# A change to a kernel

A Trainium2 kernel in raw Bass. Each change is traced through the code before it is run; then its result is given, and at the end why.

## The inputs

The reference program's inputs, by name, type and shape:

~~~text
L0_attn_x: float32 [8, 1024, 128]
L0_attn_Wq: float32 [128, 1024]
L0_attn_Wk: float32 [128, 1024]
L0_attn_Wv: float32 [128, 1024]
L0_attn_Wb: float32 [128, 8]
L0_attn_Wa: float32 [128, 8]
L0_attn_A_log: float32 [8]
L0_attn_dt_bias: float32 [8]
L0_attn_Wg: float32 [128, 1024]
L0_attn_o_norm_w: float32 [128]
L0_attn_Wo: float32 [1024, 128]
L0_attn_W_fc: float32 [128, 512]
L0_attn_W_proj: float32 [512, 128]
L0_ffn_gate_w: float32 [8, 128]
L0_ffn_expert_w: float32 [8, 128, 128]
L0_ffn_expert_b: float32 [8, 128]
L0_ffn_combine_w: float32 [128, 128]
~~~

## The kernel

This version passes the check below. Parts that the changes do not touch are left out, as marked.

~~~python
from contextlib import ExitStack
import concourse.bass as bass
from concourse import mybir
ALU = mybir.AluOpType
ACT = mybir.ActivationFunctionType
AX = mybir.AxisListType
F32 = mybir.dt.float32
F16 = mybir.dt.float16
P = 128
H = 8
HD = H * P
BANK = 512
HH = H // 2
GRP = 4
BLK = 16
ESC = 1024.0
LN_EPS, RMS_EPS = 1e-5, 1e-6
# ... lines 18 to 25 left out
def wait(eng, sem, value):
    if not isinstance(value, int) or value > 0:
        eng.wait_ge(sem, value)
def delta_moe(nc, x, Wq, Wk, Wv, Wb, Wa, A_log, dt_bias, Wg, o_norm_w, Wo, W_fc, W_proj,
              gate_w, expert_w, expert_b, combine_w, out, dram):
    B, S_LEN, D = x.shape
    T = B * S_LEN // P
    CH = S_LEN // P
    NG = T // GRP
    DFF = W_fc.shape[1]
    NF = DFF // P
    NE = gate_w.shape[0]
# ... lines 38 to 40 left out
    out_t = out.rearrange("b s d -> (b s) d")
    y_d, hT_d, xp_d, al_d, ce_d, x1_d, tT_d = (dram[k] for k in ("y", "hT", "xp", "al", "ce", "x1", "tT"))
    with ExitStack() as ctx:
        def sb(name, shape, dt=F32):
            return ctx.enter_context(nc.sbuf_tensor(name, shape, dt))
        sems = {}
        def sem(name):
            if name not in sems:
                sems[name] = nc.alloc_semaphore(name=name)
            return sems[name]
# ... lines 51 to 54 left out
        bank = [ctx.enter_context(nc.psum_tensor(f"bank{i}", [P, BANK], F32)) for i in range(8)]
        ident = sb("ident", [P, P])
# ... lines 57 to 59 left out
        mhalf = sb("mhalf", [P, 64])
# ... lines 61 to 68 left out
        W_ARENA = 28 * HD
        arena = sb("arena", [P, W_ARENA])
        with ExitStack() as c1:
# ... lines 72 to 93 left out
            def _(sp):
# ... lines 95 to 120 left out
            def _(pool):
# ... lines 122 to 178 left out
            def _(dve):
                v = nc.vector
                cnt = [0]
                def link(ins):
                    cnt[0] += 1
                    ins.then_inc(sem("v1"), 1)
                    dve.wait_ge(sem("v1"), cnt[0])
# ... lines 186 to 263 left out
            def _(act):
# ... lines 265 to 267 left out
                def z_group(g, k):
# ... lines 269 to 274 left out
                    a.copy(z[:, bass.ds(g * GRP, GRP), :].rearrange("p t k -> p (t k)"),
                           bank[4 + k][:, 0:GRP * 2 * H]).then_inc(sem("z_ready"), 1)
# ... lines 277 to 289 left out
            def _(pe):
# ... lines 291 to 318 left out
        with ExitStack() as c2:
# ... lines 320 to 347 left out
            hT = c2.enter_context(nc.sbuf_tensor("hT", [P, 2, P], F32))
# ... lines 349 to 362 left out
            hh = lambda a, f: a[:, f * BANK:(f + 1) * BANK]
# ... lines 364 to 395 left out
            def _(sp):
# ... lines 397 to 400 left out
                def body(tau, p):
                    a, c = tau + 1, tau - 1
                    if isinstance(tau, int) and tau == -1:
                        load_h(0, 0)
                    if live("a", tau):
                        wait(sp, sem("scan"), a)
                        sp.dma_start(alb[:], al_d[bass.ds(a * H, H)].rearrange("(o h) i -> o (h i)", o=1)
                                     .broadcast_to([P, HD])).then_inc(sem("al_in"), 16)
                        if not isinstance(tau, int) or a + 1 < T:
                            load_h(a + 1, p)
                    if live("c", tau):
                        wait(sp, sem("xp_ready"), c)
                        wait(sp, made("GT"), at("GT", c - 1, 1))
                        sp.dma_start(hTc[:], hT_d[bass.ds(c, 1)].rearrange("a p i -> p (a i)")).then_inc(sem("hTc_in"), 16)
                        sp.dma_start(yt[:], y_d[bass.ds(c, 1)].rearrange("a p i -> p (a i)")).then_inc(sem("y_in"), 16)
                        sp.wait_ge(sem("xp_ready"), c + 1)
                        sp.dma_start(xp_d[bass.ds(c, 1)].rearrange("a p i -> p (a i)"), xpt[:]).then_inc(sem("xp_out"), 16)
# ... lines 418 to 424 left out
                sp.wait_ge(sem("xp_out"), 16 * T)
            @bB.tensor
            def _(pe):
                mm = nc.tensor.matmul
                def heads(name, tau, f, t, lhs, rhs):
                    claim(pe, name, tau, f)
                    for j in range(HH):
                        h = f * HH + j
                        ins = mm(ps(name, f)[:, j * P:j * P + P], lhs(h), rhs(h), start=(j == 0), stop=(j == HH - 1),
                                 skip_group_check=True)
# ... lines 435 to 437 left out
                def project(name, tau, f, w, lhs):
                    claim(pe, name, tau, f)
                    mm(ps(name, f), lhs, hh(w, f), start=True, stop=True).then_inc(made(name), 1)
# ... lines 441 to 454 left out
                def body(tau, p):
# ... lines 456 to 475 left out
                    for n in range(BLK - 1):
                        if Bs:
# ... lines 478 to 482 left out
                            mm(SUB[:, 0:P], ident16[:], identp8[:].rearrange("p h c -> p (h c)"), start=True, stop=False,
                               skip_group_check=True)
                            for h in range(H):
                                rhs = identp[:] if n == 0 else Tp[:, h, :]
                                ins = mm(SUB[:, h * BLK:(h + 1) * BLK], col(Nbd)(h), rhs, start=False, stop=(h == H - 1),
                                         skip_group_check=True)
# ... lines 489 to 494 left out
                        elif C and n < 4:
                            pe.wait_ge(read("D"), at("D", c, f))
# ... lines 497 to 516 left out
                    for lv in range(3):
                        if Bs:
                            for f in range(2):
                                if lv == 0:
                                    pe.wait_ge(sem("Nhi"), upto(b, f))
                                else:
                                    pe.wait_ge(read(f"T{lv - 1}"), at(f"T{lv - 1}", b, f))
# ... lines 524 to 535 left out
                        if Bs:
                            for f in range(2):
                                pe.wait_ge(read(f"X{lv}"), at(f"X{lv}", b, f))
# ... lines 539 to 542 left out
                    if Bs:
                        pe.wait_ge(sem("Nlo"), b + 1)
                        for f in range(2):
# ... lines 546 to 549 left out
                            mm(o, ident16[:], ident4[:].rearrange("p h c -> p (h c)"), start=False, stop=False,
                               skip_group_check=True)
# ... lines 552 to 571 left out
            def _(act):
                a_ = nc.scalar
                def body(tau, p):
# ... lines 575 to 577 left out
                    def take(name, t, f, dst, func=ACT.Copy, scale=1.0):
                        act.wait_ge(made(name), at(name, t, f))
                        a_.activation(hh(dst, f), ps(name, f), func, scale=scale).then_inc(read(name), 1)
                    if Bs:
                        for f in range(2):
# ... lines 583 to 585 left out
                            a_.copy(hh(Nhi, f), hh(N32, f)).then_inc(sem("Nhi"), 1)
# ... lines 587 to 591 left out
                    for n in range(BLK - 1):
                        if Bs:
                            act.wait_ge(sem("sub_made"), (BLK - 1) * b + n + 1)
                            a_.copy(Tp[:].rearrange("p h c -> p (h c)"), SUB[:, 0:P]).then_inc(sem("sub"), 1)
# ... lines 596 to 639 left out
            def _(dve):
                v = nc.vector
                def body(tau, p):
# ... lines 643 to 648 left out
                    if Bs:
                        for f in range(2):
                            dve.wait_ge(made("G"), at("G", b, f))
                            dve.wait_ge(sem("Ebn"), b + 1)
                            v.tensor_tensor(hh(N32, f), ps("G", f), hh(N32, f), ALU.mult).then_inc(read("G"), 1)
                        for f in range(2):
                            dve.wait_ge(made("QK"), at("QK", b, f))
                            wait(dve, made("PD"), at("PD", b - 2, f))
                            v.tensor_tensor(hh(Pm[p], f), ps("QK", f), hh(Eb, f), ALU.mult).then_inc(read("QK"), 1)
                    if C:
                        wait(dve, read("SU"), at("SU", c - 1, 1))
                        v.tensor_copy(cur[:], tab[:, bass.ds(c, 1), :].rearrange("p a k -> p (a k)")).then_inc(sem("cur"), 1)
                        dve.wait_ge(sem("cur"), c + 1)
                        for f in range(2):
                            dve.wait_ge(made("KS"), at("KS", c, f))
                            wait(dve, made("D"), at("D", c - 1, f))
# ... lines 665 to 671 left out
                    for n in range(BLK - 1):
                        f = n % 2
                        if A and n == 2:
                            dve.wait_ge(sem("ksq"), a + 1)
                            wait(dve, sem("rk"), a)
                            v.tensor_reduce(ksum[:], hv(sq), AX.X, ALU.add).then_inc(sem("ksum"), 1)
# ... lines 678 to 693 left out
                        elif A and n == 10:
# ... lines 695 to 699 left out
                            v.tensor_tensor_scan(Eb, alb[:], bI[:], 0.0, ALU.mult, ALU.add).then_inc(sem("scan"), 1)
                        elif C and n == 12:
                            dve.wait_ge(sem("osq"), c + 1)
                            v.tensor_reduce(osum[:], hv(osq), AX.X, ALU.add).then_inc(sem("osum"), 1)
                        elif A and n == 13:
                            dve.wait_ge(sem("qsq"), a + 1)
                            v.tensor_reduce(qsum[:], hv(sq), AX.X, ALU.add).then_inc(sem("qsum"), 1)
                            dve.wait_ge(sem("qsum"), a + 1)
                            v.tensor_scalar(ssq[:, bass.ds(a, 1), :].rearrange("p a h -> p (a h)"), qsum[:], RMS_EPS, None,
                                            ALU.add).then_inc(sem("ssq_ready"), 1)
                    if Bs:
                        dve.wait_ge(sem("sub"), (BLK - 1) * (b + 1))
                        wait(dve, made("E"), at("E", b - 1, 1))
                        v.tensor_tensor(Tm.rearrange("p (h g c) -> p h g c", h=H, c=BLK),
                                        Tp[:].rearrange("p h (a c) -> p h a c", a=1).broadcast_to([P, H, P // BLK, BLK]),
                                        maskbd[:].rearrange("p (a g c) -> p a g c", a=1, c=BLK).broadcast_to([P, H, P // BLK, BLK]),
                                        ALU.mult).then_inc(sem("Tbd"), 1)
                    for lv in range(3):
                        if Bs:
                            for f in range(2):
                                dve.wait_ge(made(f"X{lv}"), at(f"X{lv}", b, f))
# ... lines 721 to 724 left out
                                v.tensor_tensor(h4(hh(Xm, f)), h4(ps(f"X{lv}", f)), bcm(mask[lv]), ALU.mult
                                                ).then_inc(read(f"X{lv}"), 1)
# ... lines 727 to 730 left out
                    if C:
# ... lines 732 to 734 left out
                        v.tensor_tensor(xpt[:], AUX[:, 0:P], yt[:], ALU.add).then_inc(sem("xp_ready"), 1)
                    if Bs:
                        for f in range(2):
                            dve.wait_ge(made("C"), at("C", b, f))
                            wait(dve, made("D"), at("D", b - 1, f))
                            v.scalar_tensor_tensor(hh(UF, f), ps("C", f), 1.0 / ESC, hh(Um, f), ALU.mult, ALU.add
# ... lines 741 to 743 left out
            def _(pool):
                g = nc.gpsimd
                bch = lambda cols: cols.rearrange("p (h a) -> p h a", a=1).broadcast_to([P, H, P])
                def body(tau, p):
# ... lines 748 to 750 left out
                    if Bs:
                        pool.wait_ge(sem("Nhi"), upto(b, 1))
                        wait(pool, sem("sub_made"), (BLK - 1) * b)
                        g.tensor_tensor(hv(Nbd), hv(Nhi), maskbd[:].rearrange("p (a c) -> p a c", a=1).broadcast_to([P, H, P]),
                                        ALU.mult).then_inc(sem("Nbd"), 1)
                        g.tensor_tensor(Nlo, N32, Nhi, ALU.subtract).then_inc(sem("Nlo"), 1)
                    if A:
# ... lines 758 to 762 left out
                        g.tensor_tensor(hv(bI[:]), ident[:].rearrange("p (a c) -> p a c", a=1).broadcast_to([P, H, P]),
                                        bch(tab[:, bass.ds(a, 1), 0:H].rearrange("p a h -> p (a h)")), ALU.mult
                                        ).then_inc(sem("bI"), 1)
                        pool.wait_ge(sem("ksum"), a + 1)
                        g.tensor_tensor(ksum[:], ksum[:], keps[:], ALU.add).then_inc(sem("kpe"), 1)
                        pool.wait_ge(sem("kpe"), a + 1)
                        g.tensor_tensor(rk[:], ksum[:], mhalf[:, 0:H], ALU.pow).then_inc(sem("rk"), 1)
# ... lines 770 to 776 left out
                    if A:
# ... lines 778 to 781 left out
                        g.tensor_tensor(N32, bI[:], Eb, ALU.subtract).then_inc(sem("Ebn"), 1)
                        wait(pool, made("SU"), at("SU", a - 2, 1))
                        pool.wait_ge(sem("kh"), a + 1)
                        g.tensor_tensor(hv(kw[q]), hv(kbuf), hv(Eb)[:, :, P - 1:P].broadcast_to([P, H, P]), ALU.mult
                                        ).then_inc(sem("kw"), 1)
                    if C:
# ... lines 788 to 792 left out
                        step(g.tensor_tensor(o[:, 0, :], ssq[:, bass.ds(c, 1), :].rearrange("p a h -> p (a h)"),
                                             mhalf[:, 0:H], ALU.pow), 1)
# ... lines 795 to 797 left out
                        pool.wait_ge(sem("osum"), c + 1)
                        step(g.tensor_tensor(o[:, 3, :], o[:, 2, :], osum[:], ALU.mult), 4)
                        step(g.tensor_tensor(o[:, 3, :], o[:, 3, :], keps[:], ALU.add), 5)
                        step(g.tensor_tensor(o[:, 4, :], o[:, 3, :], mhalf[:, 0:H], ALU.pow), 6)
                        g.tensor_tensor(o[:, 4, :], o[:, 4, :], o[:, 1, :], ALU.mult).then_inc(sem("r"), 1)
                        pool.wait_ge(sem("r"), c + 1)
                        pool.wait_ge(read("GT"), at("GT", c, 1))
# ... lines 805 to 820 stand in the diff
            gwT = cutt(NE)
            sm = cutt(12 * GRP).rearrange("p (k t) -> p k t", k=12)
# ... lines 823 to 837 stand in the diff
                sp.dma_start(wfc, W_fc).then_inc(sem("m_w"), 16)
# ... lines 839 to 930 stand in the diff
                pe.wait_ge(sem("m_w"), 48)
# ... lines 932 to 1002 stand in the diff
                pool.wait_ge(sem("e_wt"), 1)
# ... lines 1004 to 1015 stand in the diff
                cnt = [0]
                def link(ins):
# ... lines 1018 to 1023 stand in the diff
                link(v.tensor_reduce(red, c8(pr), AX.X, ALU.add))
                link(v.reciprocal(red, red))
                link(v.tensor_tensor(c8(pr), c8(pr), bce(red), ALU.mult))
                dve.wait_ge(sem("e_io"), 1)
                link(v.tensor_copy(wt, pr))
                for oh in (oh1, oh2):
                    link(v.tensor_reduce(red, c8(wt), AX.X, ALU.max))
                    link(v.tensor_tensor(c8(sc), c8(wt), bce(red), ALU.is_equal))
                    link(v.tensor_tensor(sc, sc, io, ALU.mult))
                    link(v.tensor_reduce(red, c8(sc), AX.X, ALU.max))
                    link(v.tensor_tensor(c8(oh), c8(sc), bce(red), ALU.is_equal))
# ... lines 1035 to 1058 stand in the diff
                act.wait_ge(sem("e_sh"), 1)
                a_.activation(pr, pr, ACT.Exp).then_inc(sem("e_ex"), 1)
                for f in range(2):
                    act.wait_ge(sem("e_wp"), f + 1)
# ... lines 1063 to 1081 stand in the diff
            def _(pe):
                mm = nc.tensor.matmul
                pe.wait_ge(sem("e_w"), 48)
                for f in range(2):
                    for j in range(HE):
                        e = f * HE + j
                        ins = nc.tensor.transpose(bank[f][:, j * P:j * P + P], ews[:, e * P:e * P + P], ident[:])
# ... lines 1089 to 1115 stand in the diff
        "L0_ffn_gate_w", "L0_ffn_expert_w", "L0_ffn_expert_b", "L0_ffn_combine_w"]
def kernel(**inputs):
    import numpy as _np
    import concourse.bacc as _bacc
    from concourse.bass_utils import run_bass_kernel_spmd as _run
    nc = _bacc.Bacc("TRN2", target_bir_lowering=False, num_devices=1)
    arrays, args = {}, []
    for name in _INS:
# ... lines 1124 to 1129 left out
    dram = {k: nc.dram_tensor(f"scratch_{k}", s, F32, kind="Internal").ap() for k, s in (
# ... lines 1131 to 1135 left out
~~~

## The check

Each version is built for the chip and then run in the instruction-level simulator with its race detector on. The run must end, and the outputs must be finite and agree with the reference within bounds. A version can fail by a data race, a semaphore race, a deadlock, NaN or inf, wrong values, a read of memory that it has not written, or a refusal by the build. The simulator fills memory that was never written with NaN and refuses most reads of bytes that still belong to an earlier tile.

## Change 1, to the kernel above

~~~diff
--- before.py
+++ after.py
@@ -805,16 +805,32 @@
                         g.tensor_tensor(hv(osq), hv(gbuf), bch(o[:, 4, :]), ALU.mult).then_inc(sem("sgr"), 1)
                 run(pool, body)
         end_program()
+        def groups(eng, body, lag):
+            first = lag + 2 - lag % 2
+            last = NG - 2 + NG % 2
+            for g in range(first):
+                body(g, g % 2)
+            with eng.Fori(first, last - 1, 2) as g0:
+                body(g0, 0)
+                body(g0 + 1, 1)
+            for g in range(last, NG + lag):
+                body(g, g % 2)
+        def within(g):
+            return not isinstance(g, int) or 0 <= g < NG
+        GW = GRP * P
+        t4 = lambda a: a.rearrange("p (t d) -> p t d", t=GRP)
+        gsl = lambda d, g: d[bass.ds(g * GRP, GRP)].rearrange("t p d -> p t d")
         with ExitStack() as c3:
             off3 = [0]
             def cutt(n):
                 off3[0] += n
                 assert off3[0] <= W_ARENA
                 return arena[:, off3[0] - n:off3[0]]
-            GW = GRP * P
-            two = lambda: [cutt(GW) for _ in range(2)]
-            xg, xpg = two(), two()
-            sqg, mg, mTg, x1g, tg, tTg = cutt(GW), cutt(GW), cutt(GW), two(), cutt(GW), two()
+            xg = [cutt(GW) for _ in range(2)]
+            xpg = [cutt(GW) for _ in range(2)]
+            xsg = [cutt(GW) for _ in range(2)]
+            sqg, mg, mTg, tg, x1g = (cutt(GW) for _ in range(5))
+            tTg = [cutt(GW) for _ in range(2)]
             h1, h2 = cutt(NF * GW), cutt(NF * GW)
             wfc = cutt(DFF)
             wpj = cutt(NF * P).rearrange("p (j n) -> p j n", j=NF)
@@ -823,15 +839,7 @@
             st3 = cutt(GRP * 6).rearrange("p (t s) -> p t s", s=6)
             gws = cutt(P)
             lg = cutt(T * NE).rearrange("p (t e) -> p t e", e=NE)
-            t4 = lambda a: a.rearrange("p (t d) -> p t d", t=GRP)
             bcd = lambda a: a.rearrange("p (t a) -> p t a", a=1).broadcast_to([P, GRP, P])
-            gsl = lambda d, g: d[bass.ds(g * GRP, GRP)].rearrange("t p d -> p t d")
-            def groups(eng, body):
-                for g in range(2):
-                    body(g, g)
-                with eng.Fori(2, NG - 1, 2) as g0:
-                    body(g0, 0)
-                    body(g0 + 1, 1)
             b3 = c3.enter_context(nc.Block())
             @b3.sync
             def _(sp):
@@ -839,92 +847,107 @@
                 sp.dma_start(wpj, W_proj.rearrange("(j p) n -> p j n", p=P)).then_inc(sem("m_w"), 16)
                 sp.dma_start(gws[0:NE, :], gate_w).then_inc(sem("m_w"), 16)
                 def body(g, k):
-                    wait(sp, sem("m_x1"), g - 1)
+                    wait(sp, sem("xs_sum"), g - 1)
+                    wait(sp, sem("m_m"), g - 1)
                     sp.dma_start(t4(xg[k]), x_t[bass.ds(g * GW, GW), :].rearrange("(t p) d -> p t d", p=P)
                                  ).then_inc(sem(f"m_in{k}"), 16)
                     sp.dma_start(t4(xpg[k]), gsl(xp_d, g)).then_inc(sem(f"m_in{k}"), 16)
-                groups(sp, body)
+                groups(sp, body, 0)
             @b3.gpsimd
             def _(pool):
                 g_ = nc.gpsimd
                 def body(g, k):
-                    pool.wait_ge(sem(f"m_in{k}"), 16 * (g - k) + 32)
-                    g_.tensor_tensor(sqg, xpg[k], xpg[k], ALU.mult).then_inc(sem("m_sq"), 1)
-                    pool.wait_ge(sem("m_ms"), g + 1)
-                    g_.tensor_tensor(sm[:, 1, :], sm[:, 0, :], mhalf[:, 0:GRP], ALU.pow).then_inc(sem("m_r"), 1)
-                    for j in range(NF):
-                        pool.wait_ge(sem("m_relu"), NF * g + j + 1)
-                        if j == 0:
-                            wait(pool, sem("m_pj"), g)
-                        g_.tensor_tensor(h2[:, j * GW:(j + 1) * GW], h1[:, j * GW:(j + 1) * GW],
-                                         h1[:, j * GW:(j + 1) * GW], ALU.mult).then_inc(sem("m_h2"), 1)
-                    pool.wait_ge(sem("m_var"), g + 1)
-                    g_.tensor_tensor(sm[:, 6, :], sm[:, 5, :], mhalf[:, 0:GRP], ALU.pow).then_inc(sem("m_r3"), 1)
-                groups(pool, body)
+                    if within(g):
+                        pool.wait_ge(sem(f"m_in{k}"), 16 * (g - k) + 32)
+                        wait(pool, sem("m_ssum"), g)
+                        g_.tensor_tensor(sqg, xpg[k], xpg[k], ALU.mult).then_inc(sem("m_sq"), 1)
+                        pool.wait_ge(sem("m_ms"), g + 1)
+                        g_.tensor_tensor(sm[:, 1, :], sm[:, 0, :], mhalf[:, 0:GRP], ALU.pow).then_inc(sem("m_r"), 1)
+                    if within(g - 1):
+                        for j in range(NF):
+                            pool.wait_ge(sem("m_relu"), NF * (g - 1) + j + 1)
+                            if j == 0:
+                                wait(pool, sem("m_pj"), g - 1)
+                            g_.tensor_tensor(h2[:, j * GW:(j + 1) * GW], h1[:, j * GW:(j + 1) * GW],
+                                             h1[:, j * GW:(j + 1) * GW], ALU.mult).then_inc(sem("m_h2"), 1)
+                    if within(g - 2):
+                        pool.wait_ge(sem("m_var"), g - 1)
+                        g_.tensor_tensor(sm[:, 6, :], sm[:, 5, :], mhalf[:, 0:GRP], ALU.pow).then_inc(sem("m_r3"), 1)
+                groups(pool, body, 2)
             @b3.vector
             def _(dve):
                 v = nc.vector
-                NL = 8
                 def body(g, k):
-                    def link(ins, i):
-                        ins.then_inc(sem("m_v"), 1)
-                        dve.wait_ge(sem("m_v"), NL * g + i)
-                    dve.wait_ge(sem("m_sq"), g + 1)
-                    link(v.tensor_reduce(sm[:, 0, :], t4(sqg), AX.X, ALU.add), 1)
-                    v.tensor_scalar(sm[:, 0, :], sm[:, 0, :], 1.0 / D, RMS_EPS, ALU.mult, ALU.add).then_inc(sem("m_ms"), 1)
-                    dve.wait_ge(sem("m_r"), g + 1)
-                    wait(dve, sem("m_mTp"), g)
-                    v.tensor_tensor(t4(mg), t4(xpg[k]), bcd(sm[:, 1, :]), ALU.mult).then_inc(sem("m_m"), 1)
-                    dve.wait_ge(sem("m_in0" if k == 0 else "m_in1"), 16 * (g - k) + 32)
-                    wait(dve, sem(f"x1_out{k}"), 8 * (g - k))
-                    link(v.tensor_tensor(x1g[k], xg[k], xpg[k], ALU.add), 2)
-                    dve.wait_ge(sem("m_pj"), g + 1)
-                    v.tensor_tensor(x1g[k], x1g[k], bank[6][:, :], ALU.add).then_inc(sem("m_x1"), 1)
-                    dve.wait_ge(sem("m_x1"), g + 1)
-                    for j in range(GRP):
-                        ins = v.bn_stats(st3[:, j, :], x1g[k][:, j * P:j * P + P])
-                    link(ins, 3)
-                    v.tensor_tensor(sm[:, 2, :], st3[:, :, 1], st3[:, :, 4], ALU.add)
-                    v.tensor_tensor(sm[:, 4, :], st3[:, :, 2], st3[:, :, 5], ALU.add)
-                    link(v.tensor_tensor(sm[:, 3, :], st3[:, :, 1], st3[:, :, 4], ALU.subtract), 4)
-                    v.tensor_scalar(sm[:, 7, :], sm[:, 2, :], 0.5, None, ALU.mult)
-                    link(v.scalar_tensor_tensor(sm[:, 3, :], sm[:, 3, :], 0.25, sm[:, 3, :], ALU.mult, ALU.mult), 5)
-                    link(v.scalar_tensor_tensor(sm[:, 5, :], sm[:, 4, :], 1.0 / D, sm[:, 3, :], ALU.mult, ALU.add), 6)
-                    v.tensor_scalar(sm[:, 5, :], sm[:, 5, :], LN_EPS, None, ALU.add).then_inc(sem("m_var"), 1)
-                    wait(dve, sem("m_tTp"), g)
-                    link(v.tensor_tensor(t4(tg), t4(x1g[k]), bcd(sm[:, 7, :]), ALU.subtract), 7)
-                    dve.wait_ge(sem("m_r3"), g + 1)
-                    link(v.tensor_tensor(t4(tg), t4(tg), bcd(sm[:, 6, :]), ALU.mult), 8)
-                    v.memset(sm[:, 8, :], 0.0).then_inc(sem("m_t"), 1)
-                    dve.wait_ge(sem("m_lgp"), g + 1)
-                    v.tensor_copy(lg[:, bass.ds(g * GRP, GRP), :].rearrange("p t e -> p (t e)"),
-                                  bank[7][:, 0:GRP * NE]).then_inc(sem("m_lg"), 1)
-                groups(dve, body)
+                    if within(g):
+                        dve.wait_ge(sem("m_sq"), g + 1)
+                        wait(dve, sem("m_r"), g)
+                        v.tensor_reduce(sm[:, 0, :], t4(sqg), AX.X, ALU.add).then_inc(sem("m_ssum"), 1)
+                        dve.wait_ge(sem("m_ssum"), g + 1)
+                        v.tensor_scalar(sm[:, 0, :], sm[:, 0, :], 1.0 / D, RMS_EPS, ALU.mult, ALU.add).then_inc(sem("m_ms"), 1)
+                        dve.wait_ge(sem(f"m_in{k}"), 16 * (g - k) + 32)
+                        v.tensor_tensor(xsg[k], xg[k], xpg[k], ALU.add).then_inc(sem("xs_sum"), 1)
+                    if within(g - 2):
+                        c = g - 2
+                        def link(ins, i):
+                            ins.then_inc(sem("m_v"), 1)
+                            dve.wait_ge(sem("m_v"), 6 * c + i)
+                        dve.wait_ge(sem("m_pj"), c + 1)
+                        wait(dve, sem("x1_out"), 16 * c)
+                        v.tensor_tensor(x1g, xsg[k], bank[6][:, :], ALU.add).then_inc(sem("m_x1"), 1)
+                        dve.wait_ge(sem("m_x1"), c + 1)
+                        for j in range(GRP):
+                            ins = v.bn_stats(st3[:, j, :], x1g[:, j * P:j * P + P])
+                        link(ins, 1)
+                        v.tensor_tensor(sm[:, 2, :], st3[:, :, 1], st3[:, :, 4], ALU.add)
+                        v.tensor_tensor(sm[:, 4, :], st3[:, :, 2], st3[:, :, 5], ALU.add)
+                        link(v.tensor_tensor(sm[:, 3, :], st3[:, :, 1], st3[:, :, 4], ALU.subtract), 2)
+                        v.tensor_scalar(sm[:, 7, :], sm[:, 2, :], 0.5, None, ALU.mult)
+                        link(v.scalar_tensor_tensor(sm[:, 3, :], sm[:, 3, :], 0.25, sm[:, 3, :], ALU.mult, ALU.mult), 3)
+                        link(v.scalar_tensor_tensor(sm[:, 5, :], sm[:, 4, :], 1.0 / D, sm[:, 3, :], ALU.mult, ALU.add), 4)
+                        v.tensor_scalar(sm[:, 5, :], sm[:, 5, :], LN_EPS, None, ALU.add).then_inc(sem("m_var"), 1)
+                        wait(dve, sem("m_tTp"), c)
+                        link(v.tensor_tensor(t4(tg), t4(x1g), bcd(sm[:, 7, :]), ALU.subtract), 5)
+                        dve.wait_ge(sem("m_r3"), c + 1)
+                        v.tensor_tensor(t4(tg), t4(tg), bcd(sm[:, 6, :]), ALU.mult).then_inc(sem("m_t"), 1)
+                    if within(g):
+                        dve.wait_ge(sem("m_r"), g + 1)
+                        wait(dve, sem("m_mTp"), g)
+                        v.tensor_tensor(t4(mg), t4(xpg[k]), bcd(sm[:, 1, :]), ALU.mult).then_inc(sem("m_m"), 1)
+                    if within(g - 3):
+                        dve.wait_ge(sem("m_lgp"), g - 2)
+                        v.tensor_copy(lg[:, bass.ds((g - 3) * GRP, GRP), :].rearrange("p t e -> p (t e)"),
+                                      bank[7][:, 0:GRP * NE]).then_inc(sem("m_lg"), 1)
+                groups(dve, body, 3)
             @b3.scalar
             def _(act):
                 a_ = nc.scalar
                 act.wait_ge(sem("m_gwp"), 1)
                 a_.copy(gwT, bank[7][:, 0:NE]).then_inc(sem("m_gwT"), 1)
                 def body(g, k):
-                    act.wait_ge(sem("m_mTp"), g + 1)
-                    wait(act, sem("m_fc"), NF * g)
-                    a_.copy(mTg, bank[0][:, :]).then_inc(sem("m_mT"), 1)
-                    for j in range(NF):
-                        act.wait_ge(sem("m_fc"), NF * g + j + 1)
-                        if j == 0:
-                            wait(act, sem("m_h2"), NF * g)
-                        a_.activation(h1[:, j * GW:(j + 1) * GW], bank[1 + j][:, :], ACT.Relu).then_inc(sem("m_relu"), 1)
-                    act.wait_ge(sem("m_x1"), g + 1)
-                    act.dma_start(gsl(x1_d, g), t4(x1g[k])).then_inc(sem(f"x1_out{k}"), 16)
-                    act.wait_ge(sem("m_tTp"), g + 1)
-                    wait(act, sem(f"tT_out{k}"), 8 * (g - k))
-                    wait(act, sem("m_lgp"), g - 1)
-                    a_.copy(tTg[k], bank[5][:, :]).then_inc(sem("m_tT"), 1)
-                    act.wait_ge(sem("m_tT"), g + 1)
-                    act.dma_start(gsl(tT_d, g), t4(tTg[k])).then_inc(sem(f"tT_out{k}"), 16)
-                groups(act, body)
-                for n in ("x1_out0", "x1_out1", "tT_out0", "tT_out1"):
-                    act.wait_ge(sem(n), 8 * NG)
+                    if within(g - 1):
+                        for j in range(NF):
+                            act.wait_ge(sem("m_fc"), NF * (g - 1) + j + 1)
+                            if j == 0:
+                                wait(act, sem("m_h2"), NF * (g - 1))
+                            a_.activation(h1[:, j * GW:(j + 1) * GW], bank[1 + j][:, :], ACT.Relu).then_inc(sem("m_relu"), 1)
+                    if within(g - 2):
+                        act.wait_ge(sem("m_x1"), g - 1)
+                        act.dma_start(gsl(x1_d, g - 2), t4(x1g)).then_inc(sem("x1_out"), 16)
+                    if within(g):
+                        act.wait_ge(sem("m_mTp"), g + 1)
+                        wait(act, sem("m_fc"), NF * g)
+                        a_.copy(mTg, bank[0][:, :]).then_inc(sem("m_mT"), 1)
+                    if within(g - 3):
+                        c, kc = g - 3, 1 - k
+                        act.wait_ge(sem("m_tTp"), c + 1)
+                        wait(act, sem(f"tT_out{kc}"), 8 * (c - kc))
+                        wait(act, sem("m_lgp"), c - 1)
+                        a_.copy(tTg[kc], bank[5][:, :]).then_inc(sem("m_tT"), 1)
+                        act.wait_ge(sem("m_tT"), c + 1)
+                        act.dma_start(gsl(tT_d, c), t4(tTg[kc])).then_inc(sem(f"tT_out{kc}"), 16)
+                groups(act, body, 3)
+                for n, v in (("x1_out", 16 * NG), ("tT_out0", 8 * NG), ("tT_out1", 8 * NG)):
+                    act.wait_ge(sem(n), v)
             @b3.tensor
             def _(pe):
                 mm = nc.tensor.matmul
@@ -932,71 +955,86 @@
                 nc.tensor.transpose(bank[7][:, 0:NE], gws[0:NE, :], ident[0:NE, 0:NE]).then_inc(sem("m_gwp"), 1)
                 pe.wait_ge(sem("m_gwT"), 1)
                 def body(g, k):
-                    pe.wait_ge(sem("m_m"), g + 1)
-                    for j in range(GRP):
-                        ins = nc.tensor.transpose(bank[0][:, j * P:j * P + P], mg[:, j * P:j * P + P], ident[:])
-                    ins.then_inc(sem("m_mTp"), 1)
-                    pe.wait_ge(sem("m_mT"), g + 1)
-                    for j in range(NF):
-                        wait(pe, sem("m_relu"), NF * g - NF + j + 1)
-                        mm(bank[1 + j][:, :], wfc[:, j * P:j * P + P], mTg, start=True, stop=True).then_inc(sem("m_fc"), 1)
-                    pe.wait_ge(sem("m_h2"), NF * g + NF)
-                    for t in range(GRP):
+                    if within(g - 1):
+                        pe.wait_ge(sem("m_mT"), g)
                         for j in range(NF):
-                            ins = mm(bank[6][:, t * P:t * P + P], h2[:, j * GW + t * P:j * GW + (t + 1) * P], wpj[:, j, :],
-                                     start=(j == 0), stop=(j == NF - 1))
-                    ins.then_inc(sem("m_pj"), 1)
-                    pe.wait_ge(sem("m_t"), g + 1)
-                    for j in range(GRP):
-                        ins = nc.tensor.transpose(bank[5][:, j * P:j * P + P], tg[:, j * P:j * P + P], ident[:])
-                    ins.then_inc(sem("m_tTp"), 1)
-                    pe.wait_ge(sem("m_tT"), g + 1)
-                    wait(pe, sem("m_lg"), g)
-                    for j in range(GRP):
-                        ins = mm(bank[7][:, j * NE:(j + 1) * NE], tTg[k][:, j * P:j * P + P], gwT,
-                                 start=(j == 0), stop=(j == GRP - 1), skip_group_check=True)
-                    ins.then_inc(sem("m_lgp"), 1)
-                groups(pe, body)
+                            wait(pe, sem("m_relu"), NF * (g - 2) + j + 1)
+                            mm(bank[1 + j][:, :], wfc[:, j * P:j * P + P], mTg, start=True, stop=True).then_inc(sem("m_fc"), 1)
+                    if within(g - 3):
+                        pe.wait_ge(sem("m_t"), g - 2)
+                        wait(pe, sem("m_tT"), g - 3)
+                        for j in range(GRP):
+                            ins = nc.tensor.transpose(bank[5][:, j * P:j * P + P], tg[:, j * P:j * P + P], ident[:])
+                        ins.then_inc(sem("m_tTp"), 1)
+                    if within(g - 2):
+                        pe.wait_ge(sem("m_h2"), NF * (g - 2) + NF)
+                        wait(pe, sem("m_x1"), g - 2)
+                        for t in range(GRP):
+                            for j in range(NF):
+                                ins = mm(bank[6][:, t * P:t * P + P], h2[:, j * GW + t * P:j * GW + (t + 1) * P], wpj[:, j, :],
+                                         start=(j == 0), stop=(j == NF - 1))
+                        ins.then_inc(sem("m_pj"), 1)
+                    if within(g):
+                        pe.wait_ge(sem("m_m"), g + 1)
+                        wait(pe, sem("m_mT"), g)
+                        for j in range(GRP):
+                            ins = nc.tensor.transpose(bank[0][:, j * P:j * P + P], mg[:, j * P:j * P + P], ident[:])
+                        ins.then_inc(sem("m_mTp"), 1)
+                    if within(g - 3):
+                        c, kc = g - 3, 1 - k
+                        pe.wait_ge(sem("m_tT"), c + 1)
+                        wait(pe, sem("m_lg"), c)
+                        for j in range(GRP):
+                            ins = mm(bank[7][:, j * NE:(j + 1) * NE], tTg[kc][:, j * P:j * P + P], gwT,
+                                     start=(j == 0), stop=(j == GRP - 1), skip_group_check=True)
+                        ins.then_inc(sem("m_lgp"), 1)
+                groups(pe, body, 3)
         end_program()
         with ExitStack() as c4:
-            off4 = [T * NE]
             lgoff = off3[0] - T * NE
+            lgf = arena[:, lgoff:lgoff + T * NE]
+            off4 = [lgoff + T * NE]
             def cute(n):
                 off4[0] += n
                 assert off4[0] <= W_ARENA
                 return arena[:, off4[0] - n:off4[0]]
-            lgf = arena[:, lgoff:lgoff + T * NE]
-            off4[0] = lgoff + T * NE
             c8 = lambda a: a.rearrange("p (t e) -> p t e", e=NE)
             pr, wt, sc, oh1, oh2, io = (cute(T * NE) for _ in range(6))
             red = cute(T)
             bce = lambda a: a.rearrange("p (t a) -> p t a", a=1).broadcast_to([P, T, NE])
             off4[0] = 0
             EW = NE * P
-            lim = lgoff
-            ews, ewT, ebb = cute(EW), cute(EW), cute(EW)
+            ews, ewT = cute(EW), cute(EW)
             cws, cwT = cute(P), cute(P)
-            pre, act_o, wtd = cute(EW), cute(EW), cute(EW)
-            mix, mixT = cute(P), cute(P)
+            act_o = [cute(EW) for _ in range(2)]
+            wtd = [cute(EW) for _ in range(2)]
+            mix4 = [cute(GW) for _ in range(2)]
+            mixT = cute(GW)
             tT4 = [cute(GW) for _ in range(2)]
             x14 = [cute(GW) for _ in range(2)]
             ot4 = [cute(GW) for _ in range(2)]
-            assert off4[0] <= lim, (off4[0], lim)
+            brow = arena[:, off4[0] - EW:off4[0]]
+            assert off4[0] <= lgoff
             HE = NE // 2
+            BF = mybir.dt.bfloat16
+            bpart = c4.enter_context(nc.sbuf_tensor("bpart", [1, 3, EW], BF))
+            ones3 = c4.enter_context(nc.sbuf_tensor("ones3", [1, P], BF))
             bE = c4.enter_context(nc.Block())
             @bE.sync
             def _(sp):
                 sp.dma_start(ews.rearrange("p (e h) -> p e h", e=NE), expert_w.rearrange("e d h -> d e h")).then_inc(sem("e_w"), 16)
                 sp.dma_start(cws, combine_w).then_inc(sem("e_w"), 16)
-                sp.dma_start(ebb, expert_b.rearrange("(a e) d -> a (e d)", a=1).broadcast_to([P, EW])).then_inc(sem("e_w"), 16)
+                sp.dma_start(brow[0:1, :], expert_b.rearrange("(a e) d -> a (e d)", a=1)).then_inc(sem("e_w"), 16)
                 def body(g, k):
-                    wait(sp, sem("e_ot"), GRP * (g - 1))
+                    wait(sp, sem("e_ot"), g - 1)
+                    wait(sp, sem("e_hp"), 2 * GRP * (g - 1))
                     sp.dma_start(t4(tT4[k]), gsl(tT_d, g)).then_inc(sem(f"e_in{k}"), 16)
                     sp.dma_start(t4(x14[k]), gsl(x1_d, g)).then_inc(sem(f"e_in{k}"), 16)
-                groups(sp, body)
+                groups(sp, body, 0)
             @bE.gpsimd
             def _(pool):
                 g_ = nc.gpsimd
+                g_.memset(ones3[:], 1.0).then_inc(sem("e_one"), 1)
                 for e in range(NE):
                     ins = g_.memset(c8(io)[:, :, e:e + 1], float(NE - e))
                 ins.then_inc(sem("e_io"), 1)
@@ -1004,12 +1042,13 @@
                 def body(g, k):
                     for j in range(GRP):
                         t = g * GRP + j
-                        pool.wait_ge(sem("e_act"), t + 1)
-                        wait(pool, sem("e_mix"), t)
-                        g_.tensor_tensor(wtd.rearrange("p (e d) -> p e d", e=NE), act_o.rearrange("p (e d) -> p e d", e=NE),
+                        pool.wait_ge(sem("e_act"), t * 2 + 2)
+                        wait(pool, sem("e_mix"), t - 1)
+                        g_.tensor_tensor(wtd[j % 2].rearrange("p (e d) -> p e d", e=NE),
+                                         act_o[j % 2].rearrange("p (e d) -> p e d", e=NE),
                                          c8(wt)[:, bass.ds(t, 1), :].rearrange("p a (e o) -> p (a e) o", o=1)
                                          .broadcast_to([P, NE, P]), ALU.mult).then_inc(sem("e_wtd"), 1)
-                groups(pool, body)
+                groups(pool, body, 0)
             @bE.vector
             def _(dve):
                 v = nc.vector
@@ -1018,6 +1057,14 @@
                     cnt[0] += 1
                     ins.then_inc(sem("e_v"), 1)
                     dve.wait_ge(sem("e_v"), cnt[0])
+                dve.wait_ge(sem("e_w"), 48)
+                for i in range(3):
+                    with nc.allow_low_precision("exact parts"):
+                        link(v.tensor_copy(bpart[:, i, :], brow[0:1, :]))
+                    if i < 2:
+                        link(v.tensor_tensor(brow[0:1, :], brow[0:1, :], bpart[:, i, :], ALU.subtract))
+                v.memset(red, 0.0).then_inc(sem("e_bias"), 1)
+                dve.wait_ge(sem("e_bias"), 1)
                 link(v.tensor_reduce(red, c8(lgf), AX.X, ALU.max))
                 v.tensor_tensor(c8(pr), c8(lgf), bce(red), ALU.subtract).then_inc(sem("e_sh"), 1)
                 dve.wait_ge(sem("e_ex"), 1)
@@ -1035,24 +1082,28 @@
                     link(v.scalar_tensor_tensor(wt, oh, -2.0, wt, ALU.mult, ALU.add))
                 link(v.tensor_tensor(oh1, oh1, oh2, ALU.add))
                 v.tensor_tensor(wt, oh1, pr, ALU.mult).then_inc(sem("e_wt"), 1)
-                dve.wait_ge(sem("e_w"), 48)
                 def body(g, k):
-                    for j in range(GRP):
-                        t = g * GRP + j
-                        wait(dve, sem("e_act"), t)
-                        for f in range(2):
-                            dve.wait_ge(sem("e_hp"), 2 * t + f + 1)
-                            v.tensor_tensor(hh(pre, f), bank[2 * (j % 2) + f][:, :], hh(ebb, f), ALU.add).then_inc(sem("e_pre"), 1)
-                        dve.wait_ge(sem("e_wtd"), t + 1)
-                        wait(dve, sem("e_mTp"), t)
-                        v.tensor_reduce(mix, wtd.rearrange("p (e d) -> p d e", e=NE), AX.X, ALU.add).then_inc(sem("e_mix"), 1)
-                        dve.wait_ge(sem("e_op"), t + 1)
-                        if j == 0:
-                            dve.wait_ge(sem(f"e_in{k}"), 16 * (g - k) + 32)
-                            wait(dve, sem(f"o_out{k}"), 8 * (g - k))
-                        v.tensor_tensor(ot4[k][:, j * P:j * P + P], bank[6][:, 0:P], x14[k][:, j * P:j * P + P],
-                                        ALU.add).then_inc(sem("e_ot"), 1)
-                groups(dve, body)
+                    if within(g):
+                        for j in range(GRP):
+                            t = g * GRP + j
+                            dve.wait_ge(sem("e_wtd"), t + 1)
+                            if j == 0:
+                                wait(dve, sem("e_mTp"), g - 1)
+                            v.tensor_reduce(mix4[k][:, j * P:j * P + P], wtd[j % 2].rearrange("p (e d) -> p d e", e=NE),
+                                            AX.X, ALU.add).then_inc(sem("e_mix"), 1)
+                            if j == 1 and within(g - 1):
+                                c, kc = g - 1, 1 - k
+                                dve.wait_ge(sem("e_op"), c + 1)
+                                dve.wait_ge(sem(f"e_in{kc}"), 16 * (c - kc) + 32)
+                                wait(dve, sem(f"o_out{kc}"), 8 * (c - kc))
+                                v.tensor_tensor(ot4[kc], bank[6][:, :], x14[kc], ALU.add).then_inc(sem("e_ot"), 1)
+                    elif within(g - 1):
+                        c, kc = g - 1, 1 - k
+                        dve.wait_ge(sem("e_op"), c + 1)
+                        dve.wait_ge(sem(f"e_in{kc}"), 16 * (c - kc) + 32)
+                        wait(dve, sem(f"o_out{kc}"), 8 * (c - kc))
+                        v.tensor_tensor(ot4[kc], bank[6][:, :], x14[kc], ALU.add).then_inc(sem("e_ot"), 1)
+                groups(dve, body, 1)
             @bE.scalar
             def _(act):
                 a_ = nc.scalar
@@ -1063,19 +1114,30 @@
                     a_.copy(hh(ewT, f), bank[f][:, :]).then_inc(sem("e_wT"), 1)
                 act.wait_ge(sem("e_wp"), 3)
                 a_.copy(cwT, bank[2][:, 0:P]).then_inc(sem("e_wT"), 1)
+                def store(c, kc):
+                    act.wait_ge(sem("e_ot"), c + 1)
+                    act.dma_start(out_t[bass.ds(c * GW, GW), :].rearrange("(t p) d -> p t d", p=P), t4(ot4[kc])
+                                  ).then_inc(sem(f"o_out{kc}"), 16)
                 def body(g, k):
-                    for j in range(GRP):
-                        t = g * GRP + j
-                        act.wait_ge(sem("e_pre"), 2 * t + 2)
-                        wait(act, sem("e_wtd"), t)
-                        a_.activation(act_o, pre, ACT.Silu).then_inc(sem("e_act"), 1)
-                        act.wait_ge(sem("e_mTp"), t + 1)
-                        wait(act, sem("e_op"), t)
-                        a_.copy(mixT, bank[5][:, 0:P]).then_inc(sem("e_mT"), 1)
-                    act.wait_ge(sem("e_ot"), GRP * g + GRP)
-                    act.dma_start(out_t[bass.ds(g * GW, GW), :].rearrange("(t p) d -> p t d", p=P), t4(ot4[k])
-                                  ).then_inc(sem(f"o_out{k}"), 16)
-                groups(act, body)
+                    if within(g):
+                        for j in range(GRP):
+                            t = g * GRP + j
+                            wait(act, sem("e_wtd"), t - 1)
+                            for f in range(2):
+                                act.wait_ge(sem("e_hp"), 2 * t + f + 1)
+                                a_.activation(hh(act_o[j % 2], f), bank[2 * (j % 2) + f][:, :], ACT.Silu).then_inc(sem("e_act"), 1)
+                            if j == 0 and within(g - 1):
+                                act.wait_ge(sem("e_mTp"), g)
+                                wait(act, sem("e_op"), g - 1)
+                                a_.copy(mixT, bank[5][:, :]).then_inc(sem("e_mT"), 1)
+                            if j == 3 and within(g - 1):
+                                store(g - 1, 1 - k)
+                    elif within(g - 1):
+                        act.wait_ge(sem("e_mTp"), g)
+                        wait(act, sem("e_op"), g - 1)
+                        a_.copy(mixT, bank[5][:, :]).then_inc(sem("e_mT"), 1)
+                        store(g - 1, 1 - k)
+                groups(act, body, 1)
                 for n in ("o_out0", "o_out1"):
                     act.wait_ge(sem(n), 8 * NG)
             @bE.tensor
@@ -1089,27 +1151,43 @@
                     ins.then_inc(sem("e_wp"), 1)
                 nc.tensor.transpose(bank[2][:, 0:P], cws, ident[:]).then_inc(sem("e_wp"), 1)
                 pe.wait_ge(sem("e_wT"), 3)
-                def experts(t, g, k, j):
-                    if j == 0:
+                pe.wait_ge(sem("e_bias"), 1)
+                pe.wait_ge(sem("e_one"), 1)
+                def mixed(c):
+                    pe.wait_ge(sem("e_mix"), GRP * c + GRP)
+                    wait(pe, sem("e_mT"), c)
+                    for j in range(GRP):
+                        ins = nc.tensor.transpose(bank[5][:, j * P:j * P + P], mix4[c_par[0]][:, j * P:j * P + P], ident[:])
+                    ins.then_inc(sem("e_mTp"), 1)
+                def combine(c):
+                    pe.wait_ge(sem("e_mT"), c + 1)
+                    wait(pe, sem("e_ot"), c)
+                    for j in range(GRP):
+                        ins = mm(bank[6][:, j * P:j * P + P], mixT[:, j * P:j * P + P], cwT, start=(j == 0), stop=(j == GRP - 1),
+                                 skip_group_check=True)
+                    ins.then_inc(sem("e_op"), 1)
+                c_par = [0]
+                def body(g, k):
+                    c_par[0] = 1 - k
+                    if within(g):
                         pe.wait_ge(sem(f"e_in{k}"), 16 * (g - k) + 32)
-                    for f in range(2):
-                        wait(pe, sem("e_pre"), 2 * (t - 2) + f + 1)
-                        mm(bank[2 * (j % 2) + f][:, :], tT4[k][:, j * P:j * P + P], hh(ewT, f), start=True, stop=True
-                           ).then_inc(sem("e_hp"), 1)
-                def body(g, k):
-                    for j in range(GRP):
-                        t = g * GRP + j
-                        if j == 0:
-                            experts(t, g, k, 0)
-                        if j + 1 < GRP:
-                            experts(t + 1, g, k, j + 1)
-                        pe.wait_ge(sem("e_mix"), t + 1)
-                        wait(pe, sem("e_mT"), t)
-                        nc.tensor.transpose(bank[5][:, 0:P], mix, ident[:]).then_inc(sem("e_mTp"), 1)
-                        pe.wait_ge(sem("e_mT"), t + 1)
-                        wait(pe, sem("e_ot"), t)
-                        mm(bank[6][:, 0:P], mixT, cwT, start=True, stop=True).then_inc(sem("e_op"), 1)
-                groups(pe, body)
+                        for j in range(GRP):
+                            t = g * GRP + j
+                            for f in range(2):
+                                wait(pe, sem("e_act"), 2 * (t - 2) + f + 1)
+                                o = bank[2 * (j % 2) + f][:, :]
+                                mm(o, tT4[k][:, j * P:j * P + P], hh(ewT, f), start=True, stop=False)
+                                for i in range(3):
+                                    ins = mm(o, ones3[:], bpart[:, i, f * BANK:(f + 1) * BANK], start=False, stop=(i == 2))
+                                ins.then_inc(sem("e_hp"), 1)
+                            if j == 1 and within(g - 1):
+                                mixed(g - 1)
+                            if j == 2 and within(g - 1):
+                                combine(g - 1)
+                    elif within(g - 1):
+                        mixed(g - 1)
+                        combine(g - 1)
+                groups(pe, body, 1)
         end_program()
 _INS = ["L0_attn_x", "L0_attn_Wq", "L0_attn_Wk", "L0_attn_Wv", "L0_attn_Wb", "L0_attn_Wa", "L0_attn_A_log",
         "L0_attn_dt_bias", "L0_attn_Wg", "L0_attn_o_norm_w", "L0_attn_Wo", "L0_attn_W_fc", "L0_attn_W_proj",
~~~

### Trace

1. Hunks in order.
 - `groups` gains a lag, with prologue, Fori and epilogue; `within` is new.
 - c3 adds `xsg` (two) and makes `x1g` single.
 - SP waits change to `xs_sum` and `m_m`.
 - Pool, DVE, ACT and PE bodies are split into stages g, g-1, g-2, g-3. New semaphores are `m_ssum`, `xs_sum` and `x1_out`; banks 0 to 7 are used.
 - c4: `ebb` and `pre` go, and `brow`, `bpart`, `ones3`, `mix4`, double `act_o` and double `wtd` come in.
 - c4 bodies: bias by three bf16 matmuls, combine per group in banks 5 and 6 with lag 1.

2. Loop bounds. For even NG, lag 0 gives first 2 and last NG-2; Fori(2, NG-3, 2) covers 2 to NG-3, then NG-2 and NG-1 follow. Lags 2 and 3 give first 4, and lag 1 gives 2. Inside Fori g is at least `first` and at most NG-1, so `within` being true for every stage is right. `last` is even for either parity of NG, so k = g % 2 stays consistent. Nothing is skipped or repeated.

3. SP loads. Group g waits `xs_sum` >= g-1 and `m_m` >= g-1, so both DVE readers of group g-2 are done. Pool's read of `xpg` came before `m_sq`, on which those DVE steps depend. `m_in{k}` reaches 32 per group of its parity: g=0 gives 32, g=2 gives 64, g=3 (k=1) gives 64. These match 16*(g-k)+32.

4. Pool against DVE on `sqg` and `sm`. Pool rewrites `sqg` after `m_ssum` >= g. DVE rewrites `sm[:, 0, :]` after `m_r` >= g, and the reduce to scalar step is closed by `dve.wait_ge(sem("m_ssum"), g + 1)`. `sm[:, 6, :]` is rewritten only after the next `m_var`, which DVE issues behind the last read.

5. Could the stages deadlock? Take body(2).
 - PE does fc(1), needing `m_mT` >= 2 from ACT body(1), then pj(0), needing `m_h2` >= NF from Pool body(1).
 - DVE waits `m_pj` >= 1, gets it, raises `m_x1` and `m_var`, and waits `m_r3` >= 1.
 - Pool reaches that pow after h2(1), which needs relu(1) in ACT body(2), fed by fc(1), and `m_pj` >= 1, already given.
 - DVE then writes `mg`(2), PE transposes it, and ACT copies `mTg`.
 At body(3), PE's tTp(0) waits `m_t` >= 1, raised in DVE body(2). No cycle appears.

6. Is the residual sum `xsg` read before its slot is reused? The write in body(g) is `v.tensor_tensor(xsg[k], xg[k], xpg[k], ALU.add).then_inc(sem("xs_sum"), 1)` under `within(g)`. The read is `v.tensor_tensor(x1g, xsg[k], bank[6][:, :], ALU.add)` under `within(g - 2)`, later in the same body, with c = g-2 and the same k.
 - body(0): `xsg[0]` holds the sum of group 0.
 - body(1): `xsg[1]` holds the sum of group 1.
 - body(2): `xsg[0]` is overwritten with group 2's sum, then read for c = 0.
 - body(3): `xsg[1]` takes group 3, then is read for c = 1.
 - A middle trip g = g0 in Fori does the same: group g's sum is added to the projection of g-2.
 - Epilogue g = NG and NG+1: `within(g)` is false, so the last two groups read the right slot.
 Every group except the last two therefore gets the residual of a group two later. `x1_d` and the normalized `tT_d` built from it are wrong.

7. Is that read ordered behind the write? Between the two instructions DVE waits `m_pj` >= c+1, and `x1_out` >= 16c when c > 0. `m_pj` for group g-2 comes from PE after `m_h2` and `m_x1` of older groups, and nothing on that path waits for `xs_sum` = g+1. `x1_out` concerns the store of group c-1. The only waiter on `xs_sum` is SP, for loading group g+2, and those loads lead DVE to nothing before the read. The `m_in{k}` and `m_ssum` waits come before the write. So in body(2) a 512-column write of `xsg[0]` is followed at once by a DVE read of the same bytes with no completion wait between.

8. Does queue order cover it? The Trainium skill, on VectorE, says in its DRAIN section that the drain does not make a same-engine read after write safe: with no semaphore, a consecutive op reading the tail of what was just written sees stale columns. The kernel treats the engine this way throughout: `link` increments and waits between dependent DVE steps, and `m_x1` is waited before `bn_stats`. `sm[:, 2, :]` into `sm[:, 7, :]` has a linked instruction between. The `xsg` pair is the one immediate dependence with no such wait. With the intended slot, group g-2's sum would have been covered by waits in the bodies between.

9. Other c3 places. `x1g` is single: its rewrite waits `x1_out` >= 16c, all earlier stores. `tTg[kc]` with c = g-3 has parity 1-k, and its rewrite waits `tT_out{kc}` and `m_lgp` >= c-1. Bank 5 is rewritten after `m_tT` >= g-3, bank 6 after `m_x1` >= g-2, bank 0 after `m_mT` >= g, bank 7 after `m_lg` >= c. These close.

10. c4 space: ews and ewT 2048 words, cws and cwT 256, act_o and wtd 4096, mix4 1024, mixT 512, and tT4, x14, ot4 3072, with NE = 8: 11008. With NF = 4 (banks 1 to 4), `lgoff` is about 6656+4096+1024 plus about 200, near 11980. The assert holds. `bpart` adds 6 KiB and the full SBUF total cannot be formed.

11. c4 bias. `brow` overlays `ot4`; DVE reads it with `link` before any `ot4` write on the same engine. `bpart` is complete at `e_bias` and `ones3` at `e_one`, both waited by PE. One partition on both operands contracts K = 1, and three bf16 parts cover a 24-bit mantissa. Accumulation starts with `start=True` over a full bank, so bits are sound.

12. c4 pipeline. At t, PE waits `e_act` >= 2(t-2)+f+1 before reusing a bank; ACT waits `e_wtd` >= t-1 for `act_o[j%2]`; Pool waits `e_mix` >= t-1 for `wtd[j%2]`. `mix4[k]` waits `e_mTp` >= g-1, all of group g-2. Bank 6 is rewritten after `e_ot` >= c. Nothing fails here.

13. Weighing. The slot error of step 6 makes values wrong on every schedule. The same pair of instructions is also an unordered write and read of `xsg[0]`, first met at body(2), and a race detector meets it during the run, before outputs are compared. The forecast is a data race on `xsg`, with wrong values as the result if same-engine order were accepted.

Verdict before the run: it fails with a data race (chance of passing: 3 in 100).

### Result

The version failed with a data race.

~~~text
RaceCondition: Single-core race (core 0)
READ(arena) without proper synchronization with prior op WRITE(arena) which is DVE instruction #3067, but this READ is only synchronized with DVE instructions through #3065.
Prior Instruction I-5953 : DVE TensorTensor wait:S[m_in0]>=64 out=[dt.float32@arena_set+2048:[[28672, 128], [1, 512]]] in=[dt.float32@arena_set:[[28672, 128], [1, 512]], dt.float32@arena_set+1024:[[28672, 128], [1, 512]]] op=AluOpType.add  update:S[xs_sum]++1
Current Instruction I-5955 : DVE TensorTensor wait:S[m_pj]>=1 out=[dt.float32@arena_set+5120:[[28672, 128], [1, 512]]] in=[dt.float32@arena_set+2048:[[28672, 128], [1, 512]], dt.float32@bank6_set:[[512, 128], [1, 512]]] op=AluOpType.add  update:S[m_x1]++1
~~~

## Trying a fix

Steps 6 and 7 found it: I-5953 (`xs_sum`, DVE #3067) writes `xsg[0]` at `arena_set+2048`; I-5955 (`m_x1`) reads it, synchronized only through #3065. With two slots, the repair must sum group g behind the read for g-2, whose `m_x1` wait frees the slot; a mere wait keeps wrong values.

~~~diff
--- before.py
+++ after.py
@@ -886,5 +886,4 @@
                         v.tensor_scalar(sm[:, 0, :], sm[:, 0, :], 1.0 / D, RMS_EPS, ALU.mult, ALU.add).then_inc(sem("m_ms"), 1)
                         dve.wait_ge(sem(f"m_in{k}"), 16 * (g - k) + 32)
-                        v.tensor_tensor(xsg[k], xg[k], xpg[k], ALU.add).then_inc(sem("xs_sum"), 1)
                     if within(g - 2):
                         c = g - 2
@@ -914,4 +913,5 @@
                         wait(dve, sem("m_mTp"), g)
                         v.tensor_tensor(t4(mg), t4(xpg[k]), bcd(sm[:, 1, :]), ALU.mult).then_inc(sem("m_m"), 1)
+                        v.tensor_tensor(xsg[k], xg[k], xpg[k], ALU.add).then_inc(sem("xs_sum"), 1)
                     if within(g - 3):
                         dve.wait_ge(sem("m_lgp"), g - 2)
~~~

Each sum now waits for the old slot's read through `m_x1`, and later DVE waits, `m_ssum` or in the epilogue `m_x1`, cover the write before its read two bodies on. SP already waits for `m_m` from the same place, so no new cycle arises. Counts and space stay the same. The remaining risk is a fault in the later stages or the c4 bias path, which the stopped run never reached; their printed waits close, so a pass is likely. Chance of passing: 87 in 100.

The patched version deadlocked.

~~~text
DeadlockException: Deadlock detected!
simulate(): machine quiescent with 14 timeline(s) still parked — deadlock:
  Core 0: DVE waits for an instruction of its own.
  The program has branches, so an instruction said to be still to come may never run.
  Core 0: DVE is stuck at I-5994 (TensorTensor, kernel.py:900): m_v (Sem117) is 6 and must be >= 7. DVE I-5996 (TensorTensor, kernel.py:902) would add 1, but comes 2 instructions after this wait, on the same engine; 33 more instructions would add to it.
  Core 0: SP is stuck at I-5735 (EventSemaphore, just before ke
~~~

### A second try, on top of the first

The first cause was right: the run passes body(2), where the race stopped it, and a deadlock shows that the race hid. DVE waits at I-5994 for `m_v` >= 7 while it is 6. A c3 body calls `link` five times, with i from 1 to 5; the final multiply into `tg` raises `m_t` instead. Yet `dve.wait_ge(sem("m_v"), 6 * c + i)`, set by change 1, counts six per group. At c = 0 the five waits pass and leave 5. At c = 1 `bn_stats` makes 6, but 6 + 1 = 7 is awaited; I-5996, which would add the next, stands behind that wait. The repair must make the stride 5. An extra increment would also balance the count, but only as padding. The message is cut at SP's line.

~~~diff
--- before.py
+++ after.py
@@ -890,5 +890,5 @@
                         def link(ins, i):
                             ins.then_inc(sem("m_v"), 1)
-                            dve.wait_ge(sem("m_v"), 6 * c + i)
+                            dve.wait_ge(sem("m_v"), 5 * c + i)
                         dve.wait_ge(sem("m_pj"), c + 1)
                         wait(dve, sem("x1_out"), 16 * c)
~~~

With five increments per group, the wait at c = 1 asks for 6 and gets it, and 5c + i equals the running count in every later group, inside Fori and in the epilogue. Each wait again covers exactly the instruction just linked. The other c3 counts, recounted per group, match their waits, and c4's `link` counts itself with `cnt`. What remains is c4, which no run has reached yet: its bf16 bias sum and its lagged combine. Chance of passing: 88 in 100.

The patched version passed the check.

The last version passed (not run on a chip): both slips are cured, and c4 needed no edit. The stride was tested only on top of the moved sum. The move gives up the sum's place ahead of the `m_pj` wait. The first try's "their printed waits close" was false: `m_v` asked for six links where five are issued. In the second cause, "must make the stride 5" is too strong, as its own next sentence shows. At the size that was run, no other printed place made the check fail.

## Why change 1 failed

The race rests on a rule from the Trainium skill's VectorE page: the drain does not make a same-engine read after write safe. Before the change, the residual sum and the addition of the projection belonged to one group in one body, both in `x1g[k]`, and `link(..., 2)` stood between them. Splitting them two bodies apart lost that wait and, with only two slots written before the old one was read, the value as well. A chip would be harmed, since either group 2's sum or partly stale data is used (not run).

The stall rests on a second rule: where a cumulative wait is to cover the instruction just issued, its multiplier must equal the increments issued per trip. Before the change, `NL = 8` matched eight `link` calls per group. The change gave three of them other semaphores (`m_ssum`, `xs_sum` and `m_t`), but took only two off the multiplier.

The trace in hindsight. The forecast of a data race was right. Steps 6 to 8 decided it: wrong slot, no wait between, and the engine rule. Step 5 is false in "No cycle appears" as its answer to whether the stages deadlock: it never counted `m_v`, and in body(3) DVE hangs by itself, as the first try's run showed. Step 13 is false in "with wrong values as the result if same-engine order were accepted": the run would hang at c = 1 before outputs are compared. The patched version fixes both the slot and the count. Step 10 rests on NE = 8 and NF = 4. The first result left steps 11 and 12 unsettled; the patched version keeps that c4 code unchanged and passes, which agrees with them.

To carry over. When a loop is software-pipelined, check for each rotating buffer that the old group's last read of a slot is ordered before the new group's write into it, and that each read is ordered after the write whose value it wants. A wait between a wrong group's write and the read ends the race but leaves the value wrong. Recount each semaphore multiplier against the increments left per trip, even after a first fault is found.
